# A change to a kernel

A Trainium2 kernel in Tile. Each change is traced through the code before it is run; then its result is given, and at the end why.

## The inputs

From the reference program:

~~~python
kernel_name = 'mk_conv_seq_d4_conv_nchw512_3b5af4'
~~~

The reference program's inputs, by name, type and shape:

~~~text
x: float32 [8, 512, 32, 32]
L0_conv_Wf: float32 [64, 512]
L0_conv_bf: float32 [64]
L0_conv_gamma_f: float32 [64]
L0_conv_beta_f: float32 [64]
L0_conv_Wg: float32 [64, 512]
L0_conv_bg: float32 [64]
L0_conv_gamma_g: float32 [64]
L0_conv_beta_g: float32 [64]
L0_conv_Wh: float32 [64, 512]
L0_conv_bh: float32 [64]
L0_conv_Wv: float32 [512, 64]
L0_conv_bv: float32 [512]
L1_conv_gamma: float32 [512]
L1_conv_beta: float32 [512]
L1_conv_wq: float32 [512, 512]
L1_conv_bq: float32 [512]
L1_conv_wk: float32 [512, 512]
L1_conv_bk: float32 [512]
L1_conv_wv: float32 [512, 512]
L1_conv_bv: float32 [512]
L1_conv_wp: float32 [512, 512]
L1_conv_bp: float32 [512]
L2_conv_W_w: float32 [384, 512]
L2_conv_W_b: float32 [384]
L2_conv_Z_w: float32 [512, 128]
L2_conv_bn_gamma: float32 [512]
L2_conv_bn_beta: float32 [512]
L2_conv_bn_mean: float32 [512]
L2_conv_bn_var: float32 [512]
L3_conv_rsign_bias: float32 [512]
L3_conv_W: float32 [512, 512]
L3_conv_bn_gamma: float32 [512]
L3_conv_bn_beta: float32 [512]
L3_conv_bn_mean: float32 [512]
L3_conv_bn_var: float32 [512]
L3_conv_pr_slope: float32 [512]
L3_conv_pr_shift: float32 [512]
L3_conv_pr_bias: float32 [512]
~~~

## The kernel

This version passes the check below. Parts that the changes do not touch are left out, as marked.

~~~python
from contextlib import ExitStack
import concourse.bass as bass
import concourse.tile as tile
from concourse import mybir
from concourse._compat import with_exitstack
from concourse.masks import make_identity
F32 = mybir.dt.float32
BF16 = mybir.dt.bfloat16
I32 = mybir.dt.int32
AF = mybir.ActivationFunctionType
ALU = mybir.AluOpType
AX = mybir.AxisListType
PSUM = bass.MemoryType.PSUM
P = 128
B = 8
C = 512
N = 1024
CC = C // P
NT = N // P
HF = 512
NH = N // HF
NTH = HF // P
MID = 64
NPAIR = B // 2
EPS = 1e-5
GROUP = 16
VEC512 = [
# ... lines 28 to 36 left out
    "L2_conv_bn_var",
    "L3_conv_rsign_bias",
    "L3_conv_bn_gamma",
    "L3_conv_bn_beta",
    "L3_conv_bn_mean",
    "L3_conv_bn_var",
    "L3_conv_pr_slope",
    "L3_conv_pr_shift",
    "L3_conv_pr_bias",
]
VEC64 = [
    "L0_conv_bf",
    "L0_conv_bg",
    "L0_conv_gamma_f",
    "L0_conv_gamma_g",
    "L0_conv_beta_f",
    "L0_conv_beta_g",
]
COL = {n: 4 * i for i, n in enumerate(VEC512)}
COL.update({n: 4 * len(VEC512) + i for i, n in enumerate(VEC64)})
COL["L2_conv_W_b"] = 4 * len(VEC512) + len(VEC64)
NCOL = COL["L2_conv_W_b"] + 2
NSTEP = 11
GUARD = 1e20
RATIO = 8.0
EBUFS = 8
@with_exitstack
def kernel_body(
    ctx: ExitStack,
    tc: tile.TileContext,
    x: bass.AP,
    w_fg: bass.AP,
    w_h: bass.AP,
    w_v0: bass.AP,
    w_q: bass.AP,
    w_k: bass.AP,
    w_v: bass.AP,
    w_p: bass.AP,
# ... lines 75 to 80 left out
):
    nc = tc.nc
    mm = nc.tensor.matmul
    const = ctx.enter_context(tc.tile_pool(name="const", bufs=1))
    wpool = ctx.enter_context(tc.tile_pool(name="weights", bufs=1))
    keep = ctx.enter_context(tc.tile_pool(name="keep", bufs=1))
    xpool = ctx.enter_context(tc.tile_pool(name="x", bufs=2))
    stat = ctx.enter_context(tc.tile_pool(name="stat", bufs=2))
    spin = ctx.enter_context(tc.tile_pool(name="spin", bufs=2))
    fpool = ctx.enter_context(tc.tile_pool(name="f", bufs=2))
    dram = ctx.enter_context(tc.tile_pool(name="dram", bufs=1, space=bass.MemoryType.DRAM))
    psum = {}
    def wide():
        return psum["wide"].tile([P, N], F32, tag="wide", name="wide")
    def quad():
        return psum["bank"].tile([P, 4, P], F32, tag="bank", name="quad")
    def bank():
        return psum["bank"].tile([P, HF], F32, tag="bank", name="bank")
    def psum_pools(stack, wides, banks):
        psum.clear()
        for name, n in (("wide", wides), ("bank", banks)):
            if n:
                psum[name] = stack.enter_context(
                    tc.tile_pool(name=f"{name}{n}", bufs=n, space=PSUM, reuse_waits="tile")
                )
    def load_x(b):
        t = xpool.tile([P, CC, N], F32, tag="x", name="xt")
        src = x[b].rearrange("(cc p) n -> p cc n", p=P)
        for cc in range(CC):
            nc.sync.dma_start(out=t[:, cc, :], in_=src[:, cc, :])
        return t
    def half(i):
        return bass.ts(i, HF)
    def side(i):
        return slice(i * MID, (i + 1) * MID)
    sbw = {}
    def load_w(name, src, shape, pool=wpool, eng=nc.sync, tag=None):
        t = pool.tile(shape, F32, tag=tag or name, name=name)
        eng.dma_start(out=t, in_=src)
        sbw[name] = t
        return t
    early = ctx.enter_context(ExitStack())
    psum_pools(early, 2, 4)
    a1 = early.enter_context(tc.tile_pool(name="a1", bufs=1))
    load_w("fg", w_fg, [P, CC, P], a1, nc.scalar)
    first = load_x(0)
    load_w("h", w_h, [P, CC, MID], a1, nc.scalar)
    ident = const.tile([P, P], F32, tag="ident", name="ident")
    make_identity(nc, ident)
    def block_ones(size, value, name):
        n = P // size
        member = const.tile([P, n], F32, tag=name + "_m", name=name + "_m")
        nc.vector.tensor_reduce(
            member, ident.rearrange("p (g j) -> p g j", j=size), AX.X, ALU.add
        )
        t = const.tile([P, n, size], F32, tag=name, name=name)
        nc.vector.tensor_scalar(
            t, member.unsqueeze(2).to_broadcast([P, n, size]), value, None, ALU.mult
        )
        return t.rearrange("p g j -> p (g j)")
    mask2 = block_ones(MID, 1.0, "mask2")
    gmat = block_ones(GROUP, 1.0 / GROUP, "gmat")
    fold = a1.tile([P, 2, MID], F32, tag="fold", name="fold")
    for i in range(2):
        nc.vector.tensor_tensor(fold[:, i, :], ident[:, 0:MID], ident[:, MID:P], ALU.add)
    nc.vector.tensor_scalar(fold, fold, 0.5, None, ALU.mult)
    fold = fold.rearrange("p g j -> p (g j)")
    ct = const.tile([P, NCOL], F32, tag="ct", name="ct")
    nc.scalar.dma_start(out=ct, in_=cols)
    bg_row = const.tile([P, P], F32, tag="bg_row", name="bg_row")
    nc.gpsimd.dma_start(out=bg_row, in_=rows[MID + C :].partition_broadcast(P))
    bvc = const.tile([P, CC], F32, tag="bvc", name="bvc")
    nc.gpsimd.dma_start(out=bvc, in_=rows[MID : MID + C].rearrange("(cc p) -> p cc", p=P))
    bhc = const.tile([P, 1], F32, tag="bhc", name="bhc")
    wv2 = const.tile([P, C], F32, tag="wv2", name="wv2")
    for i in range(2):
        both = side(i)
        nc.gpsimd.dma_start(out=bhc[both, :], in_=rows[0:MID].rearrange("(p o) -> p o", o=1))
        nc.gpsimd.dma_start(out=wv2[both, :], in_=w_v0)
    quarters = const.tile([P, NSTEP], F32, tag="quarters", name="quarters")
    for s in range(NSTEP):
        nc.gpsimd.memset(quarters[:, s : s + 1], 0.25**s)
    def vec(name):
        return ct[:, COL[name] : COL[name] + CC]
    def col(name, i):
        return ct[:, COL[name] + i : COL[name] + i + 1]
    def rsqrt_eps(pool, var, n, name):
        v = pool.tile([P, n], F32, tag=name + "_v", name=name + "_v")
        r = pool.tile([P, n], F32, tag=name + "_r", name=name + "_r")
        e = pool.tile([P, n], F32, tag=name + "_e", name=name + "_e")
        nc.vector.tensor_scalar(v, var, EPS, None, ALU.add)
        nc.scalar.activation(e, v, AF.Sqrt)
        nc.vector.reciprocal(r, e)
        nc.vector.tensor_tensor(e, r, r, ALU.mult)
        nc.vector.tensor_tensor(e, e, v, ALU.mult)
        nc.vector.tensor_scalar(e, e, -0.5, 1.5, ALU.mult, ALU.add)
        nc.vector.tensor_tensor(r, r, e, ALU.mult)
        return r
    f_dram = [dram.tile([P, HF], F32, name=f"f_dram{b}") for b in range(B)]
    gm = [keep.tile([P, 3, P], F32, tag=f"gm{j}", name=f"gm{j}") for j in range(NPAIR)]
    sw3 = wpool.tile([P, CC, C], BF16, tag="sw3", name="sw3")
    sa3 = const.tile([P, CC], F32, tag="sa3", name="sa3")
    cb3 = const.tile([P, CC], F32, tag="cb3", name="cb3")
    inv2 = const.tile([P, CC], F32, tag="inv2", name="inv2")
    bb2 = const.tile([P, CC], F32, tag="bb2", name="bb2")
    wu = wpool.tile([P, CC, C], F32, tag="wu", name="wu")
    wo = wpool.tile([P, CC, C], F32, tag="wo", name="wo")
    bu = const.tile([P, CC], F32, tag="bu", name="bu")
    bo = const.tile([P, CC], F32, tag="bo", name="bo")
    bvo = const.tile([P, CC], F32, tag="bvo", name="bvo")
    su = wpool.tile([P, 3, 2, C // 2], F32, tag="su", name="su")
    so = wpool.tile([P, 3, 2, C // 2], F32, tag="so", name="so")
    order = [B - 2, B - 1] + list(range(B - 2))
    resident, pvs = {}, {}
    def evacuate(k, dst, ps, bias):
        if k % 2:
            nc.scalar.activation(dst, ps, AF.Identity, bias=bias)
        else:
            nc.vector.tensor_scalar(dst, ps, bias, None, ALU.add)
    def load_f(b):
        t = fpool.tile([P, HF], F32, tag="f", name="fb")
        nc.sync.dma_start(out=t, in_=f_dram[b])
        return t
    def weights0(b):
        rr = side(b % 2)
        ps = bank()
        mm(out=ps, lhsT=gm[b // 2][rr, 0, :], rhs=wv2[rr, :], start=True, stop=True)
        t = fpool.tile([P, C], F32, tag="pv", name="pv", bufs=2)
        if b % 2:
            nc.vector.tensor_copy(t, ps)
        else:
            nc.scalar.copy(t, ps)
        return t
    def quarters_of(t, rows, cols):
        return [t[:, rows[k], cols[m]] for m in range(2) for k in range(2)]
    def sums_of(a, more):
        a11, a12, a21, a22 = a
        s1, s2, s4 = more
        tt = nc.vector.tensor_tensor
        tt(s1, a21, a22, ALU.add)
        tt(s2, s1, a11, ALU.subtract)
        tt(a21, a11, a21, ALU.subtract)
        tt(s4, a12, s2, ALU.subtract)
        return {"A11": a11, "A12": a12, "A22": a22, "S1": s1, "S2": s2, "S3": a21, "S4": s4}
    def differences_of(b, more):
        b11, b12, b21, b22 = b
        t1, t2, t4 = more
        tt = nc.vector.tensor_tensor
        tt(t1, b12, b11, ALU.subtract)
        tt(t2, b22, t1, ALU.subtract)
        tt(b12, b22, b12, ALU.subtract)
        tt(t4, b21, t2, ALU.subtract)
        return {"B11": b11, "B21": b21, "B22": b22, "T1": t1, "T2": t2, "T3": b12, "T4": t4}
    def seven(term, c11, c12, c21, c22, b1=None, b2=None, exp=None):
        def move(dst, ps, bias):
            if bias is None:
                nc.scalar.copy(dst, ps)
            else:
                nc.scalar.activation(dst, ps, AF.Identity, bias=bias)
        def plus(ps, bias, u, dst):
            if bias is None:
                nc.vector.tensor_tensor(dst, ps, u, ALU.add)
            else:
                nc.vector.scalar_tensor_tensor(dst, ps, bias, u, ALU.add, ALU.add)
# ... lines 245 to 269 left out
    def product_of(lt, rhs, view=None, parts=1):
        def term(ps, ka, kb, first, last):
            fresh = ps is None
            if fresh:
# ... lines 274 to 288 left out
    def enter(xt, f, pv):
        st = stat.tile([P, CC, NH, 6], F32, tag="st1", name="st1")
        mv = stat.tile([P, CC, 2], F32, tag="mv1", name="mv1")
        for oc in range(CC):
# ... lines 293 to 309 left out
        ps = bank()
        mean = stat.tile([P, CC], F32, tag="mean1", name="mean1")
        dev = stat.tile([P, CC], F32, tag="dev1", name="dev1")
        nc.vector.tensor_tensor(mv[:, :, 0], mv[:, :, 0], bo, ALU.subtract)
        mm(out=ps[:, 0:CC], lhsT=gmat, rhs=mv[:, :, 0], start=True, stop=True)
# ... lines 315 to 319 left out
        ps = bank()
        mm(out=ps[:, 0:CC], lhsT=gmat, rhs=dev, start=True, stop=True)
        sc = rsqrt_eps(stat, ps[:, 0:CC], CC, "r1")
        bi = stat.tile([P, CC], F32, tag="bi1", name="bi1")
# ... lines 324 to 330 left out
    def normal(env, xt):
        sc, bi = norm
        ht = env["big"].tile([P, CC, N], F32, tag="h", name="h")
        for cc in range(CC):
            s1, b1 = sc[:, cc : cc + 1], bi[:, cc : cc + 1]
            if cc % 2:
                nc.scalar.activation(ht[:, cc, :], xt[:, cc, :], AF.Identity, bias=b1, scale=s1)
            else:
                nc.vector.tensor_scalar(ht[:, cc, :], xt[:, cc, :], s1, b1, ALU.mult, ALU.add)
        return ht
    chunks = [slice(0, 2), slice(2, 4)]
    def split_h(env, ht):
        hs = env["big"].tile([P, 3, 2, HF], F32, tag="hs", name="hs")
        b = [ht[:, chunks[k], half(n)] for k in range(2) for n in range(2)]
        return differences_of(b, [hs[:, i] for i in range(3)])
    def make_u(env, hb, got):
        ut = env["big"].tile([P, CC, N], F32, tag="uv", name="ut")
# ... lines 348 to 362 left out
        us = env["big"].tile([P, 3, 2, HF], F32, tag="us", name="us")
# ... lines 364 to 381 left out
    def scores1(env, hb, ua, es):
        scale = float(C) ** -0.5
        esum = env["small"].tile([P, N], F32, tag="esum", name="esum", bufs=1)
        for i in range(NTH):
            lo, hi = (env["e"].tile([P, N], F32, tag="e", name="e") for _ in range(2))
# ... lines 387 to 402 left out
    def values1(env, xt, vt, es, r, more):
        tt = nc.vector.tensor_tensor
        small = env["small"]
# ... lines 406 to 413 left out
        )
        def group(ps, a, e, r_, first, last):
            for t in range(NTH):
                mm(
                    out=ps,
                    lhsT=a[:, t, bass.ts(r_, P)],
                    rhs=e[t],
                    start=first and t == 0,
                    stop=last and t == NTH - 1,
                    skip_group_check=True,
                )
        def scaled(dst, oc, h):
            nc.vector.tensor_tensor(dst, dst, r[:, h, :], ALU.mult)
            xs = xt[:, oc, half(h)]
            nc.gpsimd.tensor_tensor(xs, xs, dst, ALU.add)
        def temp(k):
            return small.tile([P, HF], F32, tag=("half_a", "half_b")[k], name="o_" + "ab"[k])
# ... lines 431 to 461 left out
        for i in range(2):
            group(pc[i], a11, e11, i, True, False)
            nc.scalar.copy(p5[i], pc[i])
            yield
        for i in range(2):
            group(pc[i], a12, e22, i, False, True)
            d = temp(i)
            tt(d, pc[i], u[i], ALU.add)
# ... lines 470 to 472 left out
        for i in range(2):
            group(pd[i], a21, e12, i, True, False)
            tt(p5[i], p5[i], u[i], ALU.add)
            tt(p5[i], pd[i], p5[i], ALU.add)
            scaled(p5[i], 2 + i, 1)
            yield
        for i in range(2):
            group(pd[i], a22, e21, i, False, True)
            tt(u[i], pd[i], u[i], ALU.add)
            scaled(u[i], 2 + i, 0)
            yield
    def project2(env, xt, fill=lambda h: None):
        big = env["big"]
        tpg = big.tile([P, 3, N], F32, tag="us", name="tpg")
        tt, pt = tpg[:, 0:1, :], tpg[:, 1:2, :]
        gt = tpg[:, 2, :].rearrange("p (t c) -> p t c", c=P)
        for h in reversed(range(NH)):
            for i, dst in enumerate((tt, pt)):
                ps = bank()
                for cc in range(CC):
                    mm(
                        out=ps,
                        lhsT=sbw["tpg"][:, cc, bass.ts(i, P)],
                        rhs=xt[:, cc, half(h)],
                        start=cc == 0,
                        stop=cc == CC - 1,
                    )
                evacuate(i, dst[:, 0, half(h)], ps, col("L2_conv_W_b", i))
                fill(h)
            ps = bank().rearrange("p (t c) -> p t c", c=P)
            for i in range(4):
                for cc in range(CC):
                    mm(
                        out=ps[:, i, :],
                        lhsT=xt[:, cc, bass.ts(4 * h + i, P)],
                        rhs=sbw["tpg"][:, cc, 2 * P : 3 * P],
                        start=cc == 0,
                        stop=cc == CC - 1,
                    )
            nc.vector.tensor_tensor(
                gt[:, bass.ts(h, 4), :], ps, bg_row.unsqueeze(1).to_broadcast([P, 4, P]), ALU.add
            )
            fill(h)
        return tt, pt, gt
    def close2(env, xt, att, h, r=None):
        for oc in range(CC):
            ps = bank()
            mm(out=ps, lhsT=sbw["z"][:, bass.ts(oc, P)], rhs=att, start=True, stop=True)
            z = env["small"].tile([P, HF], F32, tag="half_b", name="z")
            if r is None:
                nc.scalar.copy(z, ps)
            else:
                nc.vector.tensor_tensor(z, ps, r, ALU.mult)
            nc.scalar.activation(
                z, z, AF.Identity, bias=bb2[:, oc : oc + 1], scale=inv2[:, oc : oc + 1]
            )
            xs = xt[:, oc, half(h)]
            nc.gpsimd.tensor_tensor(xs, xs, z, ALU.add)
    def leave(env, xt, dst, fill=lambda h: None):
        small = env["small"]
        for h in range(NH):
            sg = env["e"].tile([P, CC, HF], BF16, tag="e", name="sg")
            for cc in range(CC):
                nc.scalar.activation(
                    sg[:, cc, :],
                    xt[:, cc, half(h)],
                    AF.Sign,
                    bias=col("L3_conv_rsign_bias", cc),
                )
            for oc in range(CC):
                cb = cb3[:, oc : oc + 1]
                ps = bank()
                for cc in range(CC):
                    mm(
                        out=ps,
                        lhsT=sw3[:, cc, bass.ts(oc, P)],
                        rhs=sg[:, cc, :],
                        start=cc == 0,
                        stop=cc == CC - 1,
                    )
                t = small.tile([P, HF], F32, tag="half_a", name="t3")
                up = small.tile([P, HF], F32, tag="half_b", name="up3")
                nc.vector.scalar_tensor_tensor(
                    t, ps, sa3[:, oc : oc + 1], xt[:, oc, half(h)], ALU.mult, ALU.add
                )
                nc.scalar.activation(up, t, AF.Relu, bias=cb)
                nc.vector.tensor_scalar(t, t, cb, 0.0, ALU.add, ALU.min)
                nc.vector.scalar_tensor_tensor(
                    t, t, col("L3_conv_pr_slope", oc), up, ALU.mult, ALU.add
                )
                nc.scalar.activation(up, t, AF.Identity, bias=col("L3_conv_pr_bias", oc))
                nc.sync.dma_start(out=dst[:, oc, half(h)], in_=up)
                fill(h)
    def channels(ap):
        return ap.rearrange("(cc p) n -> p cc n", p=P)
    def scores2(env, pt, tt, fill):
        es, esum = [], None
        for t in range(NT):
            e = env["e"].tile([P, N], F32, tag="e", name="e")
            for h in range(NH):
                ps = bank()
                mm(
                    out=ps,
                    lhsT=pt[:, 0, bass.ts(t, P)],
                    rhs=tt[:, 0, half(h)],
                    start=True,
                    stop=True,
                )
                nc.scalar.activation(e[:, half(h)], ps, AF.Exp, scale=float(P) ** -0.5)
            if t == 1:
                esum = env["small"].tile([P, N], F32, tag="esum", name="esum", bufs=1)
                nc.vector.tensor_tensor(esum, es[0], e, ALU.add)
            elif t:
                nc.vector.tensor_tensor(esum, esum, e, ALU.add)
            es.append(e)
            fill(t)
        return es, esum
    def inverse_sums(env, esum, row):
        ps = bank()
        for h in range(NH):
            mm(
                out=ps[side(h), :],
                lhsT=ones2[:, 0:MID],
                rhs=esum[:, half(h)],
                start=True,
                stop=True,
            )
        r = env["small"].tile([P, HF], F32, tag="rsum", name="rsum", bufs=1)
        nc.vector.reciprocal(r, ps)
        full = env["small"].tile([P, NH, HF], F32, tag="rfull", name="rfull", bufs=1)
        for h in range(NH):
            for i in range(2):
                nc.sync.dma_start(out=full[side(i), h, :], in_=r[side(h), :])
        for h in range(NH):
            nc.sync.dma_start(
                out=guard[4 * row : 4 * row + 4, h, :],
                in_=r[h * MID : h * MID + 1, :].rearrange("o (a b) -> o a b", b=P),
            )
        return full
    def entering(n):
        b = order[n]
        f = load_f(b)
        def steps():
            while b // 2 not in ready:
                next(behind)
            if b % 2 == 0:
                for i in (b, b + 1):
                    pvs[i] = weights0(i)
            yield from enter(resident[b], f, pvs.pop(b))
        return steps()
    def fast(env, n, hb, ua):
        b = order[n]
        xt = resident.pop(b)
        more = n + 1 < B
        ahead = entering(n + 1) if more else iter(())
        count = [0]
        def chore(every):
            count[0] += 1
            if count[0] % every == 0:
                next(behind, None)
        es = [None] * NT
        for k, _ in enumerate(scores1(env, hb, ua, es)):
            if k >= 7 and k % 3 == 0:
                next(ahead, None)
            chore(2)
# ... lines 638 to 640 left out
        vt = env["big"].tile([P, NT, C], F32, tag="uv", name="vt")
        r = None
        for _ in make_v(hb, vt):
            if r is None:
                r = inverse_sums(env, esum, n)
            chore(2)
        scratch = env["big"].tile([P, 3, N], F32, tag="us", name="scratch")
        got = []
        steps = iter(())
        for k, _ in enumerate(values1(env, xt, vt, es, r, scratch)):
            chore(2)
            if k == 5 and more:
                nxt = resident[order[n + 1]]
                hb = split_h(env, normal(env, nxt))
        if more:
            steps = make_u(env, hb, got)
        def fill(k=1):
            for _ in range(k):
                next(steps, None)
        tt, pt, gt = project2(env, xt, lambda h: fill(1 - h))
        es, esum = scores2(env, pt, tt, lambda t: fill(t % 2))
        atts = []
        for h in range(NH):
            ps = bank()
            for t in range(NT):
                mm(
                    out=ps,
                    lhsT=gt[:, t, :],
                    rhs=es[t][:, half(h)],
                    start=t == 0,
                    stop=t == NT - 1,
                )
            att = env["small"].tile([P, HF], F32, tag="half_a", name="att")
            nc.scalar.copy(att, ps)
            atts.append(att)
            if h == 0:
                r = inverse_sums(env, esum, B + n)
        close2(env, xt, atts[0], 0, r[:, 0, :])
        fill()
        close2(env, xt, atts[1], 1, r[:, 1, :])
        fill(2)
        leave(env, xt, channels(out[b]), lambda h: fill(1 - h))
        for _ in steps:
            pass
        if n + 2 < B and order[n + 2] not in resident:
            resident[order[n + 2]] = load_x(order[n + 2])
        return hb, got[0] if more else None
    def chain(j, split):
        ff, gg, gh = (gm[j][:, i, :] for i in range(3))
        tr = spin.tile([P, NSTEP + 1], F32, tag="tr", name="tr")
        def column(name):
            return spin.tile([P, 1], F32, tag=name, name=name)
        def products(a, at):
            ps = [bank()] if not split else [bank(), bank()]
            pa, pb = ps[0][:, 0:P], ps[-1][:, 0:P] if split else ps[0][:, P : 2 * P]
            mm(out=pa, lhsT=at, rhs=a, start=True, stop=True)
            mm(out=pb, lhsT=a, rhs=at, start=True, stop=True)
            return ps[0], pa, pb
        def evict(got, r=None, again=None, full=None):
            both, pa, pb = got
            cur = spin.tile([P, 2, P], F32, tag="cur", name="cur")
            parts = [(cur[:, 0], pa), (cur[:, 1], pb)]
            if not split:
                parts = [(cur.rearrange("p i c -> p (i c)"), both[:, 0 : 2 * P])]
            for i, (dst, ps) in enumerate(parts):
                if r is None:
                    if i or not split:
                        nc.scalar.copy(dst, ps)
                    else:
                        nc.vector.tensor_copy(dst, ps)
                elif i:
                    nc.scalar.activation(dst, ps, AF.Copy, scale=full)
                elif again is None:
                    nc.vector.tensor_scalar(dst, ps, r, None, ALU.mult)
                else:
                    nc.vector.tensor_scalar(dst, ps, r, again, ALU.mult, ALU.mult)
            return cur
        def diagonal(u, v):
            d = spin.tile([P, P], F32, tag="diag", name="diag", bufs=1)
            t = column("tj")
            nc.vector.tensor_tensor(d, u, v, ALU.mult)
            nc.vector.tensor_reduce(t, d, AX.X, ALU.add)
            return t
        def total(t, s):
            ps = bank()
            mm(out=ps[:, 0:1], lhsT=mask2, rhs=t, start=True, stop=True)
            nc.vector.tensor_copy(tr[:, s : s + 1], ps[:, 0:1])
# ... lines 728 to 742 left out
        for s in range(1, NSTEP + 1):
            cur = evict(products(cur[:, 0], cur[:, 1]))
            yield
            got = products(cur[:, 0], cur[:, 1])
            if t is None:
                cur = evict(got)
            else:
                total(t, s - 1)
                r, r2, r4 = column("r"), column("r2"), column("r4")
# ... lines 752 to 755 left out
                cur = evict(got, r2, r2, r4)
            t = diagonal(cur[:, 0], ident)
            yield
        total(t, NSTEP)
        ln = spin.tile([P, NSTEP], F32, tag="ln", name="ln")
# ... lines 761 to 763 left out
        nc.vector.tensor_reduce(rsig, ln, AX.X, ALU.add)
        nc.scalar.activation(rsig, rsig, AF.Exp, scale=-0.125)
        nc.vector.tensor_tensor(rsig, rsig, root, ALU.mult)
        for i in range(2):
            rr = side(i)
            nc.vector.tensor_scalar(
                ff[rr, :].rearrange("p (i c) -> p i c", c=MID),
                gh[rr, rr].unsqueeze(1).to_broadcast([MID, 2, MID]),
                rsig[rr, :],
                None,
# ... lines 774 to 779 left out
    def chains():
        for j in rest:
            yield from chain(j, False)
    behind = chains()
    env = {}
    a2 = early.enter_context(tc.tile_pool(name="a2", bufs=2))
    fs, gs = ([a1.tile([P, HF], F32, tag=f"{n}{b}", name=f"{n}{b}") for b in range(B)] for n in "fg")
    ht_pair = [a1.tile([P, NT, P], F32, tag=f"ht{j}", name=f"ht{j}") for j in range(NPAIR)]
    st = a1.tile([P, 2, B, 6], F32, tag="st", name="st")
    def turn(b, src, dst, k):
        tp = quad()
        for i in range(4):
            nc.tensor.transpose(tp[:, i, :], src[:, bass.ts(i, P)], ident)
        to = dst.rearrange("p (h t) c -> p h t c", t=4)[:, :, :, side(b % 2)]
        tp = tp.rearrange("p t (h c) -> p h t c", c=MID)
        if k:
            nc.scalar.copy(to, tp)
        else:
            nc.vector.tensor_copy(to, tp)
    def sign_weights():
        w3 = sbw["w3"]
        absw = a1.tile([P, 2, C], F32, tag="absw", name="absw")
        for cc in range(CC):
            nc.scalar.activation(sw3[:, cc, :], w3[:, cc, :], AF.Sign)
            nc.scalar.activation(absw[:, min(cc, 1), :], w3[:, cc, :], AF.Abs)
            if cc:
                nc.vector.tensor_tensor(absw[:, 0, :], absw[:, 0, :], absw[:, 1, :], ALU.add)
        return absw[:, 0, :]
    def scale_signs(total):
        ones = a1.tile([P, 1], F32, tag="ones", name="ones")
        nc.vector.memset(ones, 1.0)
        ps = bank()
        for oc in range(CC):
            mm(
                out=ps[:, oc : oc + 1],
                lhsT=total[:, bass.ts(oc, P)],
                rhs=ones,
                start=True,
                stop=True,
            )
        a = rsqrt_eps(a1, vec("L3_conv_bn_var"), CC, "r3")
        nc.vector.tensor_tensor(a, a, vec("L3_conv_bn_gamma"), ALU.mult)
        nc.vector.tensor_tensor(cb3, a, vec("L3_conv_bn_mean"), ALU.mult)
        nc.vector.tensor_tensor(cb3, vec("L3_conv_bn_beta"), cb3, ALU.subtract)
        nc.vector.tensor_tensor(cb3, cb3, vec("L3_conv_pr_shift"), ALU.subtract)
        nc.vector.scalar_tensor_tensor(sa3, ps[:, 0:CC], 1.0 / C, a, ALU.mult, ALU.mult)
        a = rsqrt_eps(a1, vec("L2_conv_bn_var"), CC, "r2")
        nc.vector.tensor_tensor(inv2, a, vec("L2_conv_bn_gamma"), ALU.mult)
        nc.vector.tensor_tensor(bb2, inv2, vec("L2_conv_bn_mean"), ALU.mult)
        nc.vector.tensor_tensor(bb2, vec("L2_conv_bn_beta"), bb2, ALU.subtract)
    later = {
        1: [("w3", w_3, a1)],
        2: [("q", w_q, a1)],
        3: [("k", w_k, a1)],
        4: [("v", w_v, a1)],
        6: [("z", w_z, wpool), ("tpg", w_tpg, wpool)],
    }
    shapes = {"z": [P, C], "tpg": [P, CC, 3 * P]}
    w0 = [sbw["fg"][:, :, 0:MID], sbw["fg"][:, :, MID:], sbw["h"]]
    last = None
    for b in range(B):
        xt = load_x(b) if b else first
        for name, src, pool in later.get(b, ()):
            load_w(name, src, shapes.get(name, [P, CC, C]), pool)
# ... lines 844 to 846 left out
        def products(i, cc):
            for h in range(NH):
                mm(
                    out=banks[i][side(h), :],
                    lhsT=w0[i][:, cc, :],
                    rhs=xt[:, cc, half(h)],
                    start=cc == 0,
                    stop=cc == CC - 1,
                )
# ... lines 856 to 859 left out
        for i in range(3):
# ... lines 861 to 863 left out
            if i == 0:
                nc.scalar.copy(fs[b], banks[i])
                nc.vector.bn_stats(st[:, 0, b, :], fs[b])
            elif i == 1:
                nc.vector.tensor_copy(gs[b], banks[i])
                nc.vector.bn_stats(st[:, 1, b, :], gs[b])
                if last is not None:
                    turn(last[0], last[1], ht_pair[last[0] // 2], 0)
        hraw = a2.tile([P, HF], F32, tag="hraw", name="hraw")
        nc.scalar.activation(hraw, banks[2], AF.Identity, bias=bhc)
        last = b, hraw
        if b == 3:
            total3 = sign_weights()
# ... lines 877 to 879 left out
    def natural(name, tag):
        t = nat[name] = a1.tile([P, CC, C], F32, tag=tag, name="nat_" + name)
# ... lines 882 to 894 left out
    def product(lt, rhs, dst):
        for i in range(CC // 2):
            ps = wide()
            for k in range(2):
                for oc in range(CC):
                    mm(
                        out=ps[:, half(k)],
                        lhsT=lt[:, oc, bass.ts(2 * i + k, P)],
                        rhs=rhs[:, oc, :],
                        start=oc == 0,
                        stop=oc == CC - 1,
                    )
                    if k == 0 or oc < CC - 1:
                        yield
            to = dst[:, 2 * i : 2 * i + 2, :].rearrange("p o c -> p (o c)")
            if i % 2:
                nc.vector.tensor_copy(to, ps)
            else:
                nc.scalar.copy(to, ps)
            yield
    def biases():
        ps = bank()
        for cc in range(CC):
            for oc in range(CC):
                mm(
                    out=ps[:, cc : cc + 1],
                    lhsT=nat["k"][:, oc, bass.ts(cc, P)],
                    rhs=col("L1_conv_bq", oc),
                    start=oc == 0,
                    stop=oc == CC - 1,
                )
            if cc == 1:
                yield
        nc.vector.tensor_copy(bu, ps[:, 0:CC])
        yield
        ps = bank()
        for oc in range(CC):
            for cc in range(CC):
                mm(
                    out=ps[:, oc : oc + 1],
                    lhsT=sbw["p"][:, cc, bass.ts(oc, P)],
                    rhs=bvc[:, cc : cc + 1],
                    start=cc == 0,
                    stop=cc == CC - 1,
                )
            if oc == 1:
                yield
        nc.vector.tensor_tensor(bo, ps[:, 0:CC], vec("L1_conv_bp"), ALU.add)
        nc.vector.tensor_tensor(bvo, bo, vec("L0_conv_bv"), ALU.add)
        yield
    def gram(j, i, lt, rhs):
        ps = bank()
# ... lines 947 to 958 left out
    def turned_pair(j):
        ft = a2.tile([P, NT, P], F32, tag="ft", name="ft")
        gt = a2.tile([P, NT, P], F32, tag="gt", name="gt")
        for src, dst in ((fs, ft), (gs, gt)):
            for i in range(2):
                turn(2 * j + i, src[2 * j + i], dst, i)
            yield ft, gt
    def grams(j):
        for ft, gt in turned_pair(j):
            yield
        for i, lt, rhs in ((0, ft, ft), (1, gt, gt), (2, ht_pair[j], gt)):
            yield from gram(j, i, lt, rhs)
    def relu(b, i):
        t = (fs, gs)[i][b]
        nc.scalar.activation(t, t, AF.Relu, bias=bi0[:, i : i + 1], scale=sc0[:, i : i + 1])
        if i == 0:
            nc.sync.dma_start(out=f_dram[b], in_=t)
    mv = a1.tile([P, 2, 2], F32, tag="mv", name="mv")
    mean = a1.tile([P, 2], F32, tag="mean", name="mean")
    dev = a1.tile([P, 2], F32, tag="dev", name="dev")
    for i in range(2):
        nc.vector.bn_aggr(mv[:, i, :], st[:, i, :, :])
    nat_q = natural("q", "w3")
    next(nat_q)
    turn(last[0], last[1], ht_pair[last[0] // 2], 0)
    ps = bank()
    mm(out=ps[:, 0:2], lhsT=fold, rhs=mv[:, :, 0], start=True, stop=True)
    nc.vector.tensor_copy(mean, ps[:, 0:2])
    nc.vector.tensor_tensor(dev, mv[:, :, 0], mean, ALU.subtract)
    nc.vector.tensor_tensor(dev, dev, dev, ALU.mult)
    nc.vector.tensor_tensor(dev, dev, mv[:, :, 1], ALU.add)
    ps = bank()
    mm(out=ps[:, 0:2], lhsT=fold, rhs=dev, start=True, stop=True)
    sc0 = rsqrt_eps(a1, ps[:, 0:2], 2, "r0")
    bi0 = a1.tile([P, 2], F32, tag="bi0", name="bi0")
    m0 = a1.tile([P, 2], F32, tag="m0", name="m0")
    c0 = COL["L0_conv_bf"]
    bias, gamma, beta = (ct[:, c0 + 2 * i : c0 + 2 * i + 2] for i in range(3))
    nc.vector.tensor_tensor(sc0, sc0, gamma, ALU.mult)
    nc.vector.tensor_tensor(m0, mean, bias, ALU.add)
    nc.vector.tensor_tensor(bi0, bias, m0, ALU.subtract)
    nc.vector.tensor_tensor(bi0, bi0, sc0, ALU.mult)
    nc.vector.tensor_tensor(bi0, bi0, beta, ALU.add)
# ... lines 1002 to 1004 left out
            relu(2 * jl + k, i)
    next(nat_q)
    nat_k = natural("k", "q")
    next(nat_k)
    next(nat_k)
    def filler():
        yield from natural("v", "k")
        load_w("p", w_p, [P, CC, C], a1, tag="v")
        yield from gram(jl, 2, ht_pair[jl], gtl)
        yield from product(nat["q"], nat["k"], wu)
        cols2 = [slice(0, C // 2), slice(C // 2, C)]
        weights["u"] = sums_of(quarters_of(wu, chunks, cols2), [su[:, i] for i in range(3)])
        for j in rest:
            yield from grams(j)
        yield from biases()
        yield from product(nat["v"], sbw["p"], wo)
        weights["o"] = sums_of(quarters_of(wo, chunks, cols2), [so[:, i] for i in range(3)])
    for ftl, gtl in turned_pair(jl):
        pass
    for i, t in ((0, ftl), (1, gtl)):
        for _ in gram(jl, i, t, t):
            pass
    todo = filler()
    relus = iter([(2 * j + k, i) for j in rest for i in range(2) for k in range(2)])
    with tc.manual_schedule(engines={mybir.EngineType.PE}):
        for _ in chain(jl, True):
            for _ in range(2):
# ... lines 1032 to 1036 left out
        for k in range(CC + 2):
            next(steps)
            for _ in range(3 if k < CC else 5):
                next(todo, None)
        for _ in todo:
            pass
    early.close()
    late = ctx.enter_context(tc.tile_pool(name="late", bufs=1))
    ones2 = late.tile([P, P], F32, tag="ones2", name="ones2")
    nc.vector.memset(ones2, 1.0)
    guard = late.tile([2 * B * 4, NH, P], F32, tag="guard", name="guard")
    bad = late.tile([1, 1], I32, tag="bad", name="bad")
    with ExitStack() as main:
        psum_pools(main, 0, 8)
        big = main.enter_context(tc.tile_pool(name="big", bufs=1, reuse_waits="tile"))
        epool = main.enter_context(tc.tile_pool(name="epool", bufs=EBUFS))
        small = main.enter_context(tc.tile_pool(name="small", bufs=3))
        env.update({"big": big, "e": epool, "small": small})
        got = []
        hb = split_h(env, normal(env, resident[order[0]]))
# ... lines 1057 to 1062 left out
        fine = small.tile([g, NH, P], F32, tag="half_a", name="fine")
        other = small.tile([g, NH, P], F32, tag="half_b", name="other")
        nbad = small.tile([g, 1], F32, tag="nbad", name="nbad")
# ... lines 1066 to 1068 left out
        for h in range(NH):
# ... lines 1070 to 1073 left out
            nc.vector.tensor_tensor(fine[one, h, :], fine[one, h, :], other[one, h, :], ALU.mult)
        nc.vector.tensor_reduce(nbad, fine.rearrange("p h n -> p (h n)"), AX.X, ALU.min)
        nc.vector.tensor_scalar(nbad, nbad, -1.0, 1.0, ALU.mult, ALU.add)
        ps = bank()
        mm(out=ps[0:1, 0:1], lhsT=nbad, rhs=ones2[0:g, 0:1], start=True, stop=True)
        nc.vector.tensor_copy(bad, ps[0:1, 0:1])
    def attention(env, scores, scale, apply):
        at = None
        for t in range(NT):
# ... lines 1083 to 1085 left out
            top = small.tile([P, 1], F32, tag="top", name="top")
            tot = small.tile([P, 1], F32, tag="tot", name="tot")
            e = env["e"].tile([P, N], F32, tag="e", name="e")
# ... lines 1089 to 1093 left out
            if t % NTH == 0:
                at = env["big"].tile([P, NT, HF], F32, tag="at", name="at")
# ... lines 1096 to 1106 left out
    def general(env, xt, b, dst):
# ... lines 1108 to 1110 left out
        ut = env["big"].tile([P, CC, N], F32, tag="u", name="u")
        vt = env["big"].tile([P, NT, C], F32, tag="v", name="v")
        for oc in range(CC):
# ... lines 1114 to 1124 left out
        for t in range(NT):
            ps = bank()
            for cc in range(CC):
                mm(
                    out=ps,
                    lhsT=ht[:, cc, bass.ts(t, P)],
                    rhs=wo[:, cc, :],
                    start=cc == 0,
# ... lines 1133 to 1135 left out
        def rows1(ps, t):
            for h in range(NH):
                for cc in range(CC):
                    mm(
                        out=ps[:, half(h)],
                        lhsT=ut[:, cc, bass.ts(t, P)],
                        rhs=ht[:, cc, half(h)],
                        start=cc == 0,
                        stop=cc == CC - 1,
                    )
        def apply1(h, at):
            for oc in range(CC):
                ps = bank()
                for t in range(NT):
                    mm(
                        out=ps,
                        lhsT=vt[:, t, bass.ts(oc, P)],
                        rhs=at[:, t, :],
                        start=t == 0,
                        stop=t == NT - 1,
                    )
                xs = xt[:, oc, half(h)]
                nc.vector.tensor_tensor(xs, ps, xs, ALU.add)
        attention(env, rows1, float(C) ** -0.5, apply1)
        tt, pt, gt = project2(env, xt)
        def rows2(ps, t):
            for h in range(NH):
                mm(
                    out=ps[:, half(h)],
                    lhsT=tt[:, 0, bass.ts(t, P)],
                    rhs=pt[:, 0, half(h)],
                    start=True,
                    stop=True,
                )
        def apply2(h, at):
            ps = bank()
            for t in range(NT):
                mm(out=ps, lhsT=gt[:, t, :], rhs=at[:, t, :], start=t == 0, stop=t == NT - 1)
            att = env["small"].tile([P, HF], F32, tag="half_a", name="att")
            nc.scalar.copy(att, ps)
            close2(env, xt, att, h)
        attention(env, rows2, float(P) ** -0.5, apply2)
        leave(env, xt, dst)
    again = nc.values_load(bad, min_val=0, max_val=P)
    with tc.If(again > 0):
        with (
            ExitStack() as stack,
            tc.tile_pool(name="gbig", bufs=1) as big,
            tc.tile_pool(name="gepool", bufs=2) as epool,
            tc.tile_pool(name="gsmall", bufs=1) as small,
        ):
            env = {"big": big, "e": epool, "small": small}
            psum_pools(stack, 2, 4)
            for a in weights.values():
                nc.vector.tensor_tensor(a["S3"], a["A11"], a["S3"], ALU.subtract)
            for b in range(B):
                xt = load_x(b)
                general(env, xt, b, channels(out[b]))
def kernel(**inputs):
    import numpy as np
    import concourse.bacc as bacc
    from concourse.bass_utils import run_bass_kernel_spmd
    def turned(w):
        o, i = w.shape
        return np.ascontiguousarray(w.T.reshape(i // P, P, o).transpose(1, 0, 2))
# ... lines 1201 to 1218 left out
    }
    nc = bacc.Bacc("TRN2", target_bir_lowering=False, num_devices=1)
    args = [
        nc.dram_tensor(f"in_{n}", v.shape, mybir.dt.from_np(v.dtype), kind="ExternalInput").ap()
        for n, v in given.items()
    ]
    args.append(nc.dram_tensor("out_0", (B, C, N), F32, kind="ExternalOutput").ap())
    with tile.TileContext(nc) as tc:
        kernel_body(tc, *args)
    r = run_bass_kernel_spmd(nc, [{f"in_{n}": v for n, v in given.items()}], core_ids=[0])
    return r.results[0]["out_0"].reshape(B, C, 32, 32)
~~~

## The check

Each version is built for the chip and then run in the instruction-level simulator with its race detector on. The run must end, and the outputs must be finite and agree with the reference within bounds. A version can fail by a data race, a semaphore race, a deadlock, NaN or inf, wrong values, a read of memory that it has not written, or a refusal by the build. The simulator fills memory that was never written with NaN and refuses most reads of bytes that still belong to an earlier tile. Tile gives a tile its slot at its first write; tiles of one tag take their slots in the order in which the code first writes them, while other ready work may be reordered; a deadlock over slots is found when the kernel is built. The race detector takes semaphore waits and drains, with what follows from them, as order. Queue order serves between TensorE's matmuls and transposes, except in the row-tile case below; on another engine it does not order a compute instruction's write after an earlier compute instruction's read, whatever the distance. It also counts as data races, when nothing orders them, two engines on one PSUM bank and 32-partition quadrant, reads included; two matmuls from different row tiles of one tiling mode into one bank and quadrant; and two Pool instructions in which different Q7 cores both read or both write the same 16 partitions, the cores being counted from each operand's start partition. A wait on an engine's compute instruction covers its earlier compute instructions. Most reads of SBUF or PSUM bytes last written under another tensor's name are refused, padding included.

## Change 1, to the kernel above

~~~diff
--- before.py
+++ after.py
@@ -5,7 +5,7 @@
 from concourse._compat import with_exitstack
 from concourse.masks import make_identity
 F32 = mybir.dt.float32
-BF16 = mybir.dt.bfloat16
+F16 = mybir.dt.float16
 I32 = mybir.dt.int32
 AF = mybir.ActivationFunctionType
 ALU = mybir.AluOpType
@@ -59,6 +59,8 @@
 NSTEP = 11
 GUARD = 1e20
 RATIO = 8.0
+PACK = 1026.0
+ROUND = 1.5 * 2.0**23
 EBUFS = 8
 @with_exitstack
 def kernel_body(
@@ -178,7 +180,12 @@
         return r
     f_dram = [dram.tile([P, HF], F32, name=f"f_dram{b}") for b in range(B)]
     gm = [keep.tile([P, 3, P], F32, tag=f"gm{j}", name=f"gm{j}") for j in range(NPAIR)]
-    sw3 = wpool.tile([P, CC, C], BF16, tag="sw3", name="sw3")
+    sw3 = wpool.tile([P, CC, C // 2], F16, tag="sw3", name="sw3")
+    round3 = const.tile([P, 1], F32, tag="round3", name="round3")
+    nc.gpsimd.memset(round3, ROUND)
+    ps3 = const.tile([P, CC], F32, tag="ps3", name="ps3")
+    pb3 = const.tile([P, CC], F32, tag="pb3", name="pb3")
+    rb3 = const.tile([P, CC], F32, tag="rb3", name="rb3")
     sa3 = const.tile([P, CC], F32, tag="sa3", name="sa3")
     cb3 = const.tile([P, CC], F32, tag="cb3", name="cb3")
     inv2 = const.tile([P, CC], F32, tag="inv2", name="inv2")
@@ -514,55 +521,59 @@
             )
             fill(h)
         return tt, pt, gt
-    def close2(env, xt, att, h, r=None):
+    def close2(env, xt, att, h, r=None, last=False):
         for oc in range(CC):
             ps = bank()
             mm(out=ps, lhsT=sbw["z"][:, bass.ts(oc, P)], rhs=att, start=True, stop=True)
+            xs = xt[:, oc, half(h)]
+            if r is None:
+                nc.vector.tensor_tensor(xs, ps, xs, ALU.add)
+                continue
             z = env["small"].tile([P, HF], F32, tag="half_b", name="z")
-            if r is None:
-                nc.scalar.copy(z, ps)
-            else:
-                nc.vector.tensor_tensor(z, ps, r, ALU.mult)
-            nc.scalar.activation(
-                z, z, AF.Identity, bias=bb2[:, oc : oc + 1], scale=inv2[:, oc : oc + 1]
-            )
-            xs = xt[:, oc, half(h)]
-            nc.gpsimd.tensor_tensor(xs, xs, z, ALU.add)
+            nc.vector.tensor_tensor(z, ps, r, ALU.mult)
+            eng = nc.vector if last and oc % 2 else nc.gpsimd
+            eng.tensor_tensor(xs, xs, z, ALU.add)
     def leave(env, xt, dst, fill=lambda h: None):
         small = env["small"]
         for h in range(NH):
-            sg = env["e"].tile([P, CC, HF], BF16, tag="e", name="sg")
+            sg = env["e"].tile([P, CC, HF], F16, tag="e", name="sg")
             for cc in range(CC):
                 nc.scalar.activation(
-                    sg[:, cc, :],
-                    xt[:, cc, half(h)],
-                    AF.Sign,
-                    bias=col("L3_conv_rsign_bias", cc),
+                    sg[:, cc, :], xt[:, cc, half(h)], AF.Sign, bias=rb3[:, cc : cc + 1]
                 )
-            for oc in range(CC):
-                cb = cb3[:, oc : oc + 1]
+            for j in range(CC // 2):
                 ps = bank()
                 for cc in range(CC):
                     mm(
                         out=ps,
-                        lhsT=sw3[:, cc, bass.ts(oc, P)],
+                        lhsT=sw3[:, cc, bass.ts(j, P)],
                         rhs=sg[:, cc, :],
                         start=cc == 0,
                         stop=cc == CC - 1,
                     )
-                t = small.tile([P, HF], F32, tag="half_a", name="t3")
-                up = small.tile([P, HF], F32, tag="half_b", name="up3")
-                nc.vector.scalar_tensor_tensor(
-                    t, ps, sa3[:, oc : oc + 1], xt[:, oc, half(h)], ALU.mult, ALU.add
-                )
-                nc.scalar.activation(up, t, AF.Relu, bias=cb)
-                nc.vector.tensor_scalar(t, t, cb, 0.0, ALU.add, ALU.min)
-                nc.vector.scalar_tensor_tensor(
-                    t, t, col("L3_conv_pr_slope", oc), up, ALU.mult, ALU.add
-                )
-                nc.scalar.activation(up, t, AF.Identity, bias=col("L3_conv_pr_bias", oc))
-                nc.sync.dma_start(out=dst[:, oc, half(h)], in_=up)
-                fill(h)
+                y2 = small.tile([P, HF], F32, tag="half_a", name="y2")
+                y1 = small.tile([P, HF], F32, tag="half_a", name="y1")
+                nc.scalar.activation(y2, ps, AF.Identity, bias=round3, scale=1.0 / PACK)
+                nc.vector.tensor_scalar(y2, y2, ROUND, None, ALU.subtract)
+                nc.vector.scalar_tensor_tensor(y1, y2, -PACK, ps, ALU.mult, ALU.add)
+                for y, oc in ((y1, j), (y2, j + 2)):
+                    nc.vector.scalar_tensor_tensor(
+                        y, y, sa3[:, oc : oc + 1], xt[:, oc, half(h)], ALU.mult, ALU.add
+                    )
+                    up = small.tile([P, HF], F32, tag="half_b", name="up3")
+                    nc.scalar.activation(up, y, AF.Relu, bias=cb3[:, oc : oc + 1])
+                    nc.scalar.activation(
+                        y,
+                        y,
+                        AF.Identity,
+                        bias=pb3[:, oc : oc + 1],
+                        scale=col("L3_conv_pr_slope", oc),
+                    )
+                    nc.vector.scalar_tensor_tensor(
+                        y, up, ps3[:, oc : oc + 1], y, ALU.mult, ALU.add
+                    )
+                    nc.sync.dma_start(out=dst[:, oc, half(h)], in_=y)
+                    fill(h)
     def channels(ap):
         return ap.rearrange("(cc p) n -> p cc n", p=P)
     def scores2(env, pt, tt, fill):
@@ -675,9 +686,9 @@
             atts.append(att)
             if h == 0:
                 r = inverse_sums(env, esum, B + n)
-        close2(env, xt, atts[0], 0, r[:, 0, :])
+        close2(env, xt, atts[0], 0, r[:, 0, :], not more)
         fill()
-        close2(env, xt, atts[1], 1, r[:, 1, :])
+        close2(env, xt, atts[1], 1, r[:, 1, :], not more)
         fill(2)
         leave(env, xt, channels(out[b]), lambda h: fill(1 - h))
         for _ in steps:
@@ -798,12 +809,15 @@
             nc.vector.tensor_copy(to, tp)
     def sign_weights():
         w3 = sbw["w3"]
+        sign = a1.tile([P, CC, C], F16, tag="sign", name="sign")
         absw = a1.tile([P, 2, C], F32, tag="absw", name="absw")
         for cc in range(CC):
-            nc.scalar.activation(sw3[:, cc, :], w3[:, cc, :], AF.Sign)
+            nc.scalar.activation(sign[:, cc, :], w3[:, cc, :], AF.Sign)
             nc.scalar.activation(absw[:, min(cc, 1), :], w3[:, cc, :], AF.Abs)
             if cc:
                 nc.vector.tensor_tensor(absw[:, 0, :], absw[:, 0, :], absw[:, 1, :], ALU.add)
+        lo, hi = sign[:, :, 0 : C // 2], sign[:, :, C // 2 :]
+        nc.vector.scalar_tensor_tensor(sw3, hi, PACK, lo, ALU.mult, ALU.add)
         return absw[:, 0, :]
     def scale_signs(total):
         ones = a1.tile([P, 1], F32, tag="ones", name="ones")
@@ -827,6 +841,19 @@
         nc.vector.tensor_tensor(inv2, a, vec("L2_conv_bn_gamma"), ALU.mult)
         nc.vector.tensor_tensor(bb2, inv2, vec("L2_conv_bn_mean"), ALU.mult)
         nc.vector.tensor_tensor(bb2, vec("L2_conv_bn_beta"), bb2, ALU.subtract)
+        nc.vector.tensor_tensor(rb3, vec("L3_conv_rsign_bias"), bb2, ALU.add)
+        nc.vector.tensor_tensor(cb3, cb3, bb2, ALU.add)
+        slope = vec("L3_conv_pr_slope")
+        nc.vector.tensor_scalar(ps3, slope, -1.0, 1.0, ALU.mult, ALU.add)
+        nc.vector.tensor_tensor(pb3, slope, cb3, ALU.mult)
+        nc.vector.tensor_tensor(pb3, pb3, vec("L3_conv_pr_bias"), ALU.add)
+    def scale_z():
+        rep = a1.tile([P, CC, P], F32, tag="absw", name="rep")
+        nc.vector.tensor_copy(rep, inv2.unsqueeze(2).to_broadcast([P, CC, P]))
+        ps = bank()
+        for oc in range(CC):
+            mm(out=ps[:, bass.ts(oc, P)], lhsT=rep[:, oc, :], rhs=ident, start=True, stop=True)
+        nc.vector.tensor_tensor(sbw["z"], sbw["z"], ps, ALU.mult)
     later = {
         1: [("w3", w_3, a1)],
         2: [("q", w_q, a1)],
@@ -1014,9 +1041,11 @@
         yield from product(nat["q"], nat["k"], wu)
         cols2 = [slice(0, C // 2), slice(C // 2, C)]
         weights["u"] = sums_of(quarters_of(wu, chunks, cols2), [su[:, i] for i in range(3)])
+        scale_z()
+        yield
+        yield from biases()
         for j in rest:
             yield from grams(j)
-        yield from biases()
         yield from product(nat["v"], sbw["p"], wo)
         weights["o"] = sums_of(quarters_of(wo, chunks, cols2), [so[:, i] for i in range(3)])
     for ftl, gtl in turned_pair(jl):
@@ -1182,7 +1211,7 @@
             ExitStack() as stack,
             tc.tile_pool(name="gbig", bufs=1) as big,
             tc.tile_pool(name="gepool", bufs=2) as epool,
-            tc.tile_pool(name="gsmall", bufs=1) as small,
+            tc.tile_pool(name="gsmall", bufs=2) as small,
         ):
             env = {"big": big, "e": epool, "small": small}
             psum_pools(stack, 2, 4)
~~~

### Trace

1. Hunks in order.
- `BF16` becomes `F16`; `PACK = 1026.0` and `ROUND = 1.5 * 2.0**23` are added.
- `sw3` becomes `[P, CC, C // 2]` F16. New const tiles are `round3`, `ps3`, `pb3`, `rb3`.
- `close2` drops the affine; with `r` None it adds PSUM into `xs`. `last` puts odd `oc` on VectorE.
- `leave` runs two matmul groups per `h` instead of four, with `y2` and `y1` on tag `half_a` and `up` on `half_b`.
- `fast` passes `not more`.
- `sign_weights` gets `sign` in a1 and a packing op.
- `scale_signs` writes `rb3`, `ps3`, `pb3` and updates `cb3`.
- `scale_z` is new: `rep` on tag `absw`, one bank, rewrite of `sbw["z"]`.
- `filler` calls `scale_z`, yields, and runs `biases` before the grams.
- `gsmall` goes to 2 bufs.

2. Is the packed weight exact in fp16? `scalar_tensor_tensor(sw3, hi, PACK, lo, ALU.mult, ALU.add)` gives ±1026 ±1, so 1025 or 1027 in magnitude. Fp16 has an 11-bit significand, so integers up to 2048 are exact. A zero sign gives 1026, 1 or 0, also exact. `hi` and `lo` are both [128, 4, 256], the same shape as `sw3`.

3. Does the product unpack? Over 4 x 128 = 512 terms, the sum is 1026*Y2 + Y1 with both at most 512 in magnitude, so at most 525824, below 2^24, and the fp32 PSUM sum is exact. Scaled by 1/1026, the fraction is at most 512/1026 = 0.49903. The rounding of the fp32 scale moves a value near 512 by about 3e-5 to 6e-5, so it stays under 0.5. Adding 1.5*2^23 lands where an ulp is 1, so the result rounds to Y2 whether the affine rounds once or twice. Subtracting `ROUND` is exact, and `y1 = -1026*y2 + ps` is exact. The suspicion of a wrong carry ends here.

4. Channel mapping: `lo` is columns 0..255 and `hi` is 256..511. `bass.ts(j, P)` for j = 0, 1 therefore yields channels j and j + 2 in 128-blocks, and `((y1, j), (y2, j + 2))` agrees. For j=1 the outputs are 1 and 3, so all four blocks are stored for each h.

5. Algebra. The old x was x0 + z*inv2 + bb2. The new x lacks bb2. The sign bias is `rb3` = rsign + bb2, and `cb3` gains bb2 after its other terms, when `bb2` has been finished by the preceding line. Old output: relu(t+cb) + slope*min(t+cb, 0) + bias. New output: (1-slope)*relu(t+cb) + slope*t + slope*cb + bias, since `ps3` = 1-slope and `pb3` = slope*cb3 + bias. These are equal. `up` is read from `y` before `y` is rewritten in place, and Tile orders that pair.

6. `scale_z`: the output at row m, column n of block oc is the sum over k of rep[k, m]*ident[k, n], which is inv2[n, oc]. That is the scale of output channel oc*128+n, the column of `sbw["z"]` it multiplies. The bank holds 512 fp32, equal to C. One input is SBUF and one PSUM, legal for VectorE. Four start=True groups sit in disjoint columns, and none accumulates across another, so cleared has_written bits do no harm. `z` is loaded at b = 6, before the filler. Both callers of `close2` use the scaled z, `general` included.

7. Who writes `inv2` and frees `absw` before `rep`? `scale_signs` does both: it writes inv2 and reads `total3` through its matmuls. Its call is in left-out lines, and `total3` is made at b == 3 in the loop, ahead of the filler. The call's position cannot be read from the print; nothing printed puts it after the filler.

8. Slots in `leave`: for j=0 y2 takes slot 0 and y1 slot 1. For j=1 y2 takes slot 2 and y1 needs one of the first two, which free after their stores; no store depends on the later tile. In `gsmall` one buffer would have stuck, since `y1` is written from a live `y2`; two suffice. The two `att` tiles of `fast` are read before `leave`, so their slots come back. `fill` is still called four times per h.

9. PSUM conflict in `leave`? ScalarE reads `ps` into `y2`, and VectorE reads `ps` only for `y1`, which also reads `y2` after the subtract. The two engines' reads of the bank are ordered by that data chain. In `close2` only VectorE reads the bank, and the Pool add reads SBUF `z`. The odd-`oc` VectorE add has both inputs at partition 0, so no quadrant mismatch arises.

10. Filler reorder. `biases` needs `nat["k"]`, `sbw["p"]` and `bvc`; `p` is loaded two lines above the gram, and nat k is still on its tag. `bo` is now written earlier relative to `enter`'s subtract. The grams move later, so the relus they need have had more trips. `chain` in its printed part yields only after `evict` or `diagonal`, holding no bank, so one bank held by `biases` across a yield leaves three of four. The final `for _ in todo` drains the extra yield. Under the manual PE order no matmul of `scale_z` waits for a later PE instruction.

11. Space in the early phase, bytes per partition. a1: fg 2048, h 1024, fold 512, fs and gs 32768, ht 16384, st 384, four weights 32768, absw 4096, sign 4096, small about 480: 94560. a2: 20480. x 32768. weights 38912, with sw3 now 2048. keep 6144, f and pv 8192, const about 4960, spin about 3330, stat about 830. Sum about 210180 against about 212,800. Growth over the passing code is 4096 - 2048 + 128 = 2176. It fits by about 2.6 KB on printed tiles; unseen tiles could eat that, and this stays the tightest point.

12. Space later. In the fallback, big tags are 76 KiB, e 8 and small about 8, below the main phase's 56 + 32 + 22 KiB, so the doubled `gsmall` is covered.

13. Other operands: `round3` is memset by Pool before use, fp16 stationary and moving operands match, and the `[P, 1]` bias and scale columns are fp32. No printed use of `BF16` remains; left-out lines cannot be checked.

14. Weighing: no printed line yields a fault. The remaining risks are early SBUF space and the unseen call of `scale_signs`. The riskiest new access is `rep` on tag `absw` reading `inv2`. The forecast is that the version will pass.

Verdict before the run: it passes the check (chance of passing: 82 in 100).

### Result

The version passed the check. It also gave the right result on a Trainium2 chip.

## Why change 1 passed

A near version deadlocked:

~~~text
DeadlockException: Deadlock detected!
Tile xt_10276 (needed by I-10277, InstDMACopy from kernel.py::112) is waiting for a slot of tag 'x' of pool 'x' (bufs=2); all of that tag's slots are held by xt_8510, xt_9393.
Tile fb_11164 (needed by I-11165, InstDMACopy from kernel.py::209) is waiting for a slot of tag 'f' of pool 'f' (bufs=2); all of that tag's slots are held by fb_10281, fb_9398.
Tile y1_9306 (needed by I-9309, InstTensorScalarPtr from kernel.py::558) is waiting for a slot of tag 'half_a' of pool 'gsmall' (bufs=1); all of that tag's slots are held by y2_9305.
[cut]
~~~

From that version to this one:

~~~diff
--- before.py
+++ after.py
@@ -1212,5 +1212,5 @@
             tc.tile_pool(name="gbig", bufs=1) as big,
             tc.tile_pool(name="gepool", bufs=2) as epool,
-            tc.tile_pool(name="gsmall", bufs=1) as small,
+            tc.tile_pool(name="gsmall", bufs=2) as small,
         ):
             env = {"big": big, "e": epool, "small": small}
~~~

The version holds most narrowly in the fallback. For each `j`, `leave` now keeps two tiles of tag `half_a` alive: `y2` is written first, then `nc.vector.scalar_tensor_tensor(y1, y2, -PACK, ps, ALU.mult, ALU.add)` reads `y2` while making the first write of `y1`. The old `leave` protected itself with one `half_a` tile, `t`, and one `half_b` tile, `up`, per trip, so one slot of each tag was enough.

With `bufs=1` in `gsmall`, `y1` needs the slot of `y2`. That slot is released only after all accessors of `y2`, among them the instruction that writes `y1` and the later store of `y2`. The near version's message names this: `y1_9306`, needed by I-9309, waits for tag `half_a` of `gsmall`, whose only slot is held by `y2_9305`. The waits of `xt_10276` and `fb_11164` are likely work stuck behind that one.

`tc.tile_pool(name="gsmall", bufs=2)` is the only line that differs, and it gives `y1` its own slot. On the next `j` the slots come back after the stores. The main pool `small` has 3. The rule is Tile's slot rule, confirmed by the message. The deadlock is found at build, so the near version never reached a chip.

The trace in hindsight. Step 8 decided it: "in gsmall one buffer would have stuck", exactly the near version's message.

Two side remarks are false. Step 10: "`p` is loaded two lines above the gram"; `load_w("p", ...)` stands directly above `yield from gram(jl, ...)`. Step 5: `bb2` "finished by the preceding line"; the `rb3` line stands between that write and the `cb3` update. Neither changes a conclusion.

Recounted and right: 525824, 0.49903 and 2176 bytes growth.

Step 7, and with it the PE order in step 10, rested on the left-out call of `scale_signs`; step 11 on unseen tiles. The pass settles both for this build. Step 14 ranked `rep` above the `half_a` pair, the place shown to break.

To carry over. When a rewritten helper keeps two tiles of one tag alive at once, and the second's first write reads the first, check the `bufs` of every pool passed to it, including the one in a rarely taken fallback.
